# A change to a kernel

A Trainium2 kernel in raw Bass. Each change is traced through the code before it is run; then its result is given, and at the end why.

## The inputs

The reference program's inputs, by name, type and shape:

~~~text
x: float32 [12500, 128]
src: int32 [212500]
dst: int32 [212500]
edge_type_16: int32 [212500]
L0_gnn_weight: float32 [8, 128, 128]
L0_gnn_w_comp: float32 [16, 8]
L0_gnn_h_bias: float32 [128]
L1_gnn_W_neigh: float32 [128, 128]
L1_gnn_W_self: float32 [128, 128]
L1_gnn_b_self: float32 [128]
~~~

## The kernel

This version passes the check below. Parts that the changes do not touch are left out, as marked.

~~~python
import concourse.bass as bass
from concourse import mybir
from contextlib import ExitStack
import math
F32 = mybir.dt.float32
I32 = mybir.dt.int32
ALU = mybir.AluOpType
ACT = mybir.ActivationFunctionType
AX = mybir.AxisListType.X
BF16 = mybir.dt.bfloat16
DVE_ONLY = [mybir.EngineType.DVE]
P = 128
WIN = 16
CPG = 8
UNROLL = 8
SLOTS = 8
AHEAD = 8
WIDE_SLOTS = 4
TPH = 4
QUAD = TPH * P
# ... lines 21 to 27 stand in the diff
EPS = 1e-5
def gnn_kernel(nc, x_in, src, dst, etype, weight, w_comp, h_bias, w_neigh, w_self, b_self, x1_rows, out):
    n_nodes, d = x_in.shape
    (n_edges,) = src.shape
# ... lines 32 to 37 left out
    etiles = -(-n_edges // (P * P))
    chunks = etiles * P
    groups = chunks // CPG
# ... lines 41 to 51 left out
    full_rows = ntiles * P
    nbodies = tiles_p // UNROLL
    assert nodes_p >= n_nodes + WIN and rest_nodes > 0 and tiles_p == TPH * bodies
    last_quad = n_nodes // QUAD
    last_tiles = ntiles - last_quad * TPH
    HALF = UNROLL // 2
    assert full_ntiles == last_quad * TPH + 1
    def done_at(k):
        return groups if k == last_quad else (17 * (k + 1) + 3) // 2
    def front(g):
        return 0 if g < PLAIN else min(FRONT, max(2 * g - 2 - 2 * BEHIND, 0) // 17)
    assert all((max(2 * g - 2 - 2 * BEHIND, 0) * 3856) >> 16 == max(2 * g - 2 - 2 * BEHIND, 0) // 17 for g in range(groups))
# ... lines 64 to 70 stand in the diff
    for q in range(units):
        g0 = (plain_units + q) * UNROLL
        room.append(math.ceil((sum(late_of(g) for g in range(g0, g0 + UNROLL)) + DRIFT) / P))
# ... lines 74 to 79 left out
        before = sum(late_of(g) for g in range(g0, g0 + h))
        after = before + late_of(g0 + h)
# ... lines 82 to 85 left out
    with ctx:
        def sb(name, shape, dt=F32):
            return ctx.enter_context(nc.sbuf_tensor(name, shape, dt))
        def pb(name, shape):
            return ctx.enter_context(nc.psum_tensor(name, shape, F32))
        def sem(name):
            return ctx.enter_context(nc.semaphore(name))
        acc = sb("acc", [P, 2, nodes_p])
        mem = acc[:, :, :].rearrange("p k n -> p (k n)")
# ... lines 95 to 101 left out
        src_t = sb("src_t", [P, chunks + SLOTS * CPG], I32)
        rel_t = sb("rel_t", [P, chunks])
        base = sb("base", [1, chunks], I32)
        span = sb("span", [1, 2], I32)
        ident = sb("ident", [P, P])
        onesm = sb("onesm", [P, P])
        lane_i = sb("lane_i", [P, P], I32)
        lanes = sb("lanes", [P, P])
        lanes_b = sb("lanes_b", [P, P], BF16)
        ones_b = sb("ones_b", [P, P], BF16)
        zeros_b = sb("zeros_b", [P, TPH, widest], BF16)
# ... lines 113 to 117 left out
        thr = sb("thr", [P, etiles + groups])
        padding = sb("padding", [P, etiles])
        expected = sb("expected", [P, etiles])
        lates = sb("lates", [P, etiles])
        lates8 = sb("lates8", [P, etiles])
# ... lines 123 to 128 stand in the diff
        late_b = sb("late_b", [P, UNROLL * CPG], BF16)
        away = sb("away", [P, UNROLL * CPG])
        base_f = sb("base_f", [1, UNROLL * CPG])
        tot_b = sb("tot_b", [UNROLL * CPG, P], BF16)
        dst_1 = sb("dst_1", [P, UNROLL * CPG], I32)
        parts_i = sb("parts_i", [P, TPH, UNROLL * CPG], I32)
# ... lines 135 to 152 left out
        xt = sb("xt", [P, TPH, P])
        rdeg = sb("rdeg", [P, 2, QUAD])
        stats = sb("stats", [P, 2, TPH, 6])
# ... lines 156 to 160 left out
        due = sb("due", [P, etiles])
        late = sb("late", [P, 2])
# ... lines 163 to 170 left out
        work0 = first_layer(chunks).rearrange("p (t e) -> p t e", t=etiles)
# ... lines 172 to 174 left out
        sums = first_layer(2 * CPG * n_bases * WIN)
        zsb = sums.rearrange("p (u c b n) -> p u c b n", u=2, c=CPG, b=n_bases)
        halves = first_layer(2 * 2 * HALF * P)
        eoh = halves[:, 0:2 * HALF * P].rearrange("p (h q e) -> p h q e", h=2, q=HALF)
        erep = halves[:, 2 * HALF * P:2 * 2 * HALF * P].rearrange("p (h q e) -> p h q e", h=2, q=HALF).bitcast(I32)
        wb = first_layer(n_bases * d).rearrange("p (b o) -> p b o", b=n_bases)
        work1 = a.rearrange("p u c b n -> p (u c b n)")[:, 4 * CPG * n_bases * WIN - chunks:4 * CPG * n_bases * WIN].rearrange("p (t e) -> p t e", t=etiles)
        work2 = a.rearrange("p u c b n -> p (u c b n)")[:, 0:chunks].rearrange("p (t e) -> p t e", t=etiles)
        work3 = xt[:, 1, :]
        late_mem = acc[:, 1, 2 * SHIFT:2 * SHIFT + 4 * CPG * REACH]
        oh2 = late_mem.rearrange("p (u c n) -> p u c n", u=4, c=CPG)
        pick_mem = acc[:, 1, 2 * SHIFT + 4 * CPG * REACH:nodes_p].bitcast(BF16)
        to_lane = pick_mem[:, 0:UNROLL * CPG * P].rearrange("p (u c n) -> p u c n", u=UNROLL, c=CPG)
        pick_mem = pick_mem[:, UNROLL * CPG * P:]
        to_col = pick_mem[:, 0:UNROLL * CPG * most].rearrange("p (u x) -> p u x", u=UNROLL)
        pick_mem = pick_mem[:, UNROLL * CPG * most:]
# ... lines 191 to 203 stand in the diff
                  for z in zps]
        lbank = [z[:, 0] for z in zbanks]
        class Sweep:
# ... lines 207 to 223 left out
        class Norm:
            def __init__(self, n):
# ... lines 226 to 232 left out
                self.turned = sem(f"q_turned{n}")
                self.xt_ready = sem(f"q_xt_ready{n}")
                self.product = sem(f"q_product{n}")
                self.deg = sem(f"q_deg{n}")
# ... lines 237 to 239 left out
                self.stats = sem(f"q_stats{n}")
# ... lines 241 to 254 left out
        s_relc = sem("s_relc")
# ... lines 256 to 263 left out
        s_dl = sem("s_dl")
# ... lines 265 to 267 left out
        s_lo = sem("s_lo")
        s_tr = sem("s_tr")
        s_trc = sem("s_trc")
# ... lines 271 to 276 stand in the diff
        quads = [(q, min(TPH, etiles - q)) for q in range(0, etiles, TPH)]
        with nc.Block() as block:
            @block.sync
            def _(sp):
                sp.dma_start(src_i[:, 0, :], src[0:P * P].rearrange("(p e) -> p e", e=P)).then_inc(s_first, 16)
                sp.wait_ge(s_pad, 2)
                for dram, tile, t0 in ((dst, dst_i, 0), (src, src_i, 1)):
# ... lines 284 to 299 left out
            def _(pool):
# ... lines 301 to 305 left out
                nc.gpsimd.memset(ident[:, :], 0.0).then_inc(s_pl, 1)
# ... lines 307 to 310 left out
                nc.gpsimd.memset(src_t[:, chunks:chunks + SLOTS * CPG], 0).then_inc(s_const, 1)
# ... lines 312 to 318 left out
            def _(act):
                act.wait_ge(s_first, 16)
                nc.scalar.copy(work3, src_i[:, 0, :]).then_inc(s_firstf, 1)
                act.wait_ge(s_firstt, 1)
                nc.scalar.copy(idx[:, :, :].rearrange("p s c -> p (s c)"), tps[0][:, 0, 0:SLOTS * CPG]).then_inc(w1.idx_ready, SLOTS)
                act.wait_ge(s_ids, 96)
                nc.scalar.copy(work0, src_i).then_inc(s_srcf, 1)
                act.wait_ge(s_bias, 16)
                parts = [(0, SHIFT, zero), (SHIFT, 2 * SHIFT, bias_col), (2 * SHIFT, nodes_p // 2, zero),
                         (nodes_p // 2, nodes_p, zero)]
                assert len(parts) == len(quads)
                act.wait_ge(s_pad, 3)
                for k, (q, m) in enumerate(quads):
                    act.wait_ge(s_tr, k + 1)
# ... lines 333 to 342 stand in the diff
                nc.vector.memset(src_i[:, etiles - 1, :], 0).then_inc(s_pad, 1)
                nc.vector.memset(zero[:, :], 0.0).then_inc(s_pad, 1)
                nc.vector.memset(onesm[:, :], 1.0)
                nc.vector.memset(epst[:, :], EPS)
# ... lines 347 to 352 stand in the diff
                nc.vector.tensor_scalar(rel_of_p_i[:, :], part_i[:, :], n_rels - 1, None, ALU.bitwise_and).then_inc(s_dl, 1)
                nc.vector.tensor_copy(lanes[:, :], lane_i[:, :]).then_inc(s_dl, 1)
                nc.vector.tensor_copy(part_f[:, 0:1], part_i[:, :]).then_inc(s_dl, 1)
                nc.vector.tensor_scalar(padding[:, :], count_i[:, 0:etiles], float(full_chunks), None,
                                        ALU.is_ge).then_inc(s_dl, 1)
                dve.wait_ge(s_dl, 4)
                nc.vector.tensor_copy(rel_of_p[:, :], rel_of_p_i[:, :])
                nc.vector.tensor_scalar(count_i[:, 0:etiles], count_i[:, 0:etiles], 3, None,
# ... lines 361 to 366 stand in the diff
                                        ALU.add).then_inc(s_dl, 1)
                nc.vector.tensor_scalar(xt[:, 0, :], lanes[:, :], float(P // 2), part_f[:, 1:2], ALU.is_ge,
                                        ALU.is_equal).then_inc(s_dl, 1)
                nc.vector.tensor_scalar(due[:, :], count_i[:, 0:etiles], QUAD / 8.5, -QUAD / 8.5, ALU.mult, ALU.add).then_inc(s_dl, 1)
                dve.wait_ge(s_dl, 10)
                nc.vector.tensor_scalar(count_v[:, :], count_v[:, :], 0.0, 3856.0, ALU.max, ALU.mult).then_inc(s_dl, 1)
                nc.vector.tensor_tensor(tri64[:, :], tri64[:, :], xt[:, 0, :], ALU.mult).then_inc(s_dl, 1)
# ... lines 374 to 376 left out
                nc.vector.tensor_scalar(thr[:, :], count_v[:, :], float(FRONT), float(QUAD), ALU.min,
                                        ALU.mult).then_inc(s_dl, 1)
                dve.wait_ge(s_dl, 14)
# ... lines 380 to 440 stand in the diff
                nc.vector.tensor_tensor(span8, units_in[:, 1, :, 0:UNROLL * CPG - 8],
                                        units_in[:, 1, :, 8:UNROLL * CPG], ALU.subtract).then_inc(s_dl, 1)
                nc.vector.tensor_tensor(gap1, seen[:, 3, 0:P - 1], seen[:, 2, 1:P],
                                        ALU.subtract).then_inc(s_dl, 1)
                nc.vector.tensor_reduce(verdict[0:etiles, 4:5], seen[:, 0, :], AX, ALU.max).then_inc(s_dl, 1)
                nc.vector.tensor_reduce(verdict[0:etiles, 5:6], seen[:, 0, :], AX, ALU.min).then_inc(s_dl, 1)
                dve.wait_ge(s_dl, 40)
                for s in range(1, 9):
                    n = UNROLL * CPG - s
                    nc.vector.tensor_tensor(wide_by[:, s - 1, :, 0:n], units_in[:, 3, :, s:s + n], units_in[:, 2, :, 0:n],
                                            ALU.subtract)
                    last = nc.vector.tensor_tensor(short_of[:, s - 1, :, 0:n], units_in[:, 1, :, 0:n],
                                                   units_in[:, 1, :, s - 1:s - 1 + n], ALU.subtract)
# ... lines 454 to 456 left out
                nc.vector.tensor_reduce(verdict[0:etiles, 3:4], gap1, AX, ALU.max).then_inc(s_dl, 1)
# ... lines 458 to 465 left out
                nc.vector.tensor_reduce(verdict[0:etiles, 7:8], wide_by.rearrange("p s h c -> p (s h c)"), AX,
                                        ALU.max).then_inc(s_dl, 1)
                nc.vector.tensor_scalar(verdict[0:etiles, 4:5], verdict[0:etiles, 4:5], -float(DRIFT), None,
                                        ALU.add).then_inc(s_dl, 1)
                nc.vector.tensor_scalar(verdict[0:etiles, 5:6], verdict[0:etiles, 5:6], -1.0, -float(DRIFT), ALU.mult,
                                        ALU.add).then_inc(s_dl, 1)
                nc.vector.tensor_scalar(verdict[0:etiles, 6:7], verdict[0:etiles, 6:7], float(P), None,
                                        ALU.add).then_inc(s_dl, 1)
                dve.wait_ge(s_dl, 45)
                nc.vector.tensor_scalar(verdict[0:etiles, 7:8], verdict[0:etiles, 7:8], float(P - 1), None,
                                        ALU.add).then_inc(s_dl, 1)
# ... lines 477 to 482 stand in the diff
                    dve.wait_ge(s_rowp, k + 1)
                    nc.vector.tensor_copy(base[0:1, q * P:(q + m) * P].rearrange("p (t e) -> p t e", t=m),
                                          lbank[k % 2][0:1, 0:m, :]).then_inc(s_relc, 1)
                dve.wait_ge(s_relc, 2 * len(quads))
                dve.wait_ge(s_rowp, len(quads) + 1)
                nc.vector.tensor_reduce(flags[0:1, 0:2], lbank[0][0:1, 0:2, :], AX, ALU.max).then_inc(s_dl, 1)
                dve.wait_ge(s_dl, 51)
                nc.vector.tensor_copy(span[0:1, 0:1], flags[0:1, 0:1]).then_inc(s_dl, 1)
                nc.vector.tensor_scalar(flags[0:1, 2:3], flags[0:1, 0:1], float(WIN), None, ALU.is_lt).then_inc(s_dl, 1)
                dve.wait_ge(s_dl, 53)
                nc.vector.scalar_tensor_tensor(out=span[0:1, 1:2], in0=flags[0:1, 1:2], scalar=0.0,
                                               in1=flags[0:1, 2:3], op0=ALU.is_le, op1=ALU.mult).then_inc(s_dl, 1)
# ... lines 495 to 498 left out
            def _(pe):
                pe.wait_ge(s_const, 5)
                pe.wait_ge(s_firstf, 1)
                nc.tensor.transpose(tps[0][:, 0, :], work3, ident[:, :]).then_inc(s_firstt, 1)
# ... lines 503 to 505 left out
                for k, (q, m) in enumerate(quads):
                    if k:
                        pe.wait_ge(s_relc, k)
                    for j in range(m):
                        last = nc.tensor.transpose(tps[1][:, j, :], work2[:, q + j, :], ident[:, :])
                    last.then_inc(s_trr, 1)
                    if k == 0:
# ... lines 513 to 518 stand in the diff
                nc.tensor.matmul(checks[0:etiles, 2, :], lo, ident[:, :], start=True, stop=True)
                nc.tensor.matmul(checks[0:etiles, 3, :], hi, ident[:, :], start=True, stop=True).then_inc(s_chk, 1)
                for k, (q, m) in enumerate(quads):
                    if k >= 2:
                        pe.wait_ge(s_relc, len(quads) + k - 1)
                    for j in range(m):
                        last = nc.tensor.matmul(lbank[k % 2][0:1, j, :], lo[:, q + j:q + j + 1], ident[:, :],
                                                start=True, stop=True)
                    last.then_inc(s_rowp, 1)
                pe.wait_ge(s_relc, 2 * len(quads) - 1)
                pe.wait_ge(s_lo, 3)
                nc.tensor.matmul(lbank[0][0:1, 0, :], wide, ident[:, :], start=True, stop=True)
                nc.tensor.matmul(lbank[0][0:1, 1, :], late[:, 0:1], ident[:, :], start=True, stop=True).then_inc(s_rowp, 1)
                for k, (q, m) in enumerate(quads):
                    if k:
                        pe.wait_ge(s_trc, k)
# ... lines 535 to 540 stand in the diff
        in_order = nc.values_load(span[0:1, 1:2], min_val=0, max_val=1,
                                  skip_runtime_bounds_check_because="a comparison's result")
        def gather_groups(pool, w, table, first=0):
            def body(i, us):
# ... lines 545 to 564 left out
        def stage_first_indices(w):
            for s in range(SLOTS):
                nc.scalar.copy(idx[:, s, :], src_t[:, s * CPG:(s + 1) * CPG]).then_inc(w.idx_ready, 1)
        def stage_indices(w, i, u):
            nc.scalar.copy(idx[:, u % SLOTS, :],
                           src_t[:, bass.ds((i * UNROLL + u + SLOTS) * CPG, CPG)]).then_inc(w.idx_ready, 1)
# ... lines 571 to 576 left out
        def add_group(dve, w, i, u, ready, kinds):
# ... lines 578 to 582 left out
            for c in range(CPG):
# ... lines 584 to 586 left out
                add = nc.vector.tensor_tensor(target, target, yps[u % 2][:, 0:kinds, c, :], ALU.add)
                add.then_inc(w.rmw if c < CPG - 1 else w.group_added, 1)
        def next_sweep(dve, w):
            nc.vector.tensor_scalar(lane[:, :], lane[:, :], float(WIN), None, ALU.add).then_inc(w.moved, 1)
# ... lines 591 to 593 left out
        def load_relations_by_body(sp, w):
# ... lines 595 to 601 left out
            def last_half():
# ... lines 603 to 610 left out
                sp.dma_start(erep[0:part, 1, HALF - 1, :],
                             etype[g0:e0].rearrange("(c e) -> c e", e=P).unsqueeze(1)
                             .to_broadcast([last_group_chunks, n_rels, P])).then_inc(w.relations_in[1], 16)
# ... lines 614 to 624 left out
        def copy_sums(act, w, i, u, indices=True):
            act.wait_ge(w.y_done, i * UNROLL + u + 1)
            act.wait_ge(w.z_done, i * UNROLL + u + 1 + 2)
            nc.scalar.copy(zsb[:, u % 2], zps[u % 2][:, :, :, :]).then_inc(w.z_copied, 1)
            if indices:
                stage_indices(w, i, u)
        def scale_onehot(dve, w, i, u):
            g = i * UNROLL + u
            h = u // HALF
            if u % HALF == 0:
                dve.wait_ge(w.wc_ready, i * 2 + h + 1)
                dve.wait_ge(w.relations_in[h], (i + 1) * 16 * HALF)
                nc.vector.tensor_scalar(eoh[:, h], erep[:, h], rel_of_p[:, 0:1], None,
                                        ALU.is_equal).then_inc(w.eoh_ready, 1)
# ... lines 639 to 776 left out
        n1, n2 = Norm("_o1"), Norm("_o2")
        with nc.If(in_order):
# ... lines 779 to 794 left out
            ruled = sem("ruled")
            step = sem("pick_step")
            loaded1, loaded2 = (n1.loaded, n1.loaded_late), (n2.loaded, n2.loaded_late)
            stored1, stored2 = (n1.stored, n1.stored_late), (n2.stored, n2.stored_late)
            unit_cols = UNROLL * CPG
# ... lines 800 to 824 left out
            turned = {k: banks[bank_of["quad", k]].rearrange("p (t e) -> p t e", t=TPH) for k in range(all_quads)}
# ... lines 826 to 862 left out
            with nc.Block() as block:
# ... lines 864 to 1004 left out
                def _(act):
                    def roots_of(n, k):
                        act.wait_ge(n.stats, k + 1)
# ... lines 1008 to 1019 left out
                    def clear_quad(k):
                        n0 = k * QUAD
                        act.wait_ge(n1.product, k + 1)
                        nc.scalar.copy(mem[:, SHIFT + n0:SHIFT + n0 + QUAD],
                                       zero[:, 0:1].to_broadcast([P, QUAD])).then_inc(n1.zeroed, 1)
                        act.wait_ge(stored1[k % 2], stores(k))
                        nc.scalar.copy(mem[:, 2 * SHIFT + n0:2 * SHIFT + n0 + QUAD],
                                       bias_col[:, 0:1].to_broadcast([P, QUAD])).then_inc(n1.zeroed, 1)
                    for g in range(groups + 6):
                        if g < groups:
                            act.wait_ge(w1.z_done, g + 1)
                            after(act, w1.y_done, g - 1)
                            nc.scalar.copy(zsb[:, g % 2], zps[g % 2][:, :, :, :]).then_inc(w1.z_copied, 1)
# ... lines 1033 to 1039 left out
                    for k in range(all_quads):
                        m = tiles_of(k)
                        act.wait_ge(n2.turned, k + 1)
                        after(act, n2.product, k)
                        nc.scalar.copy(xt[:, 0:m, :], tps[1][:, 0:m, :]).then_inc(n2.xt_ready, 1)
# ... lines 1045 to 1047 left out
                def _(dve):
                    def add_windows(n, k, base_n, sums):
# ... lines 1050 to 1052 left out
                        nc.vector.tensor_tensor(xout[:, k % 2, 0:m], xin[:, k % 2, 0:m], sums[:, 0:m, :],
                                                ALU.add).then_inc(n.added, 1)
                    def quad_stats(n, k):
# ... lines 1056 to 1064 left out
                        last.then_inc(n.stats, 1)
                    def quad_factors(n, k):
# ... lines 1067 to 1070 left out
                        nc.vector.scalar_tensor_tensor(out=shift[:, :], in0=mv[:, :, 0], scalar=-1.0, in1=rstd[:, :],
                                                       op0=ALU.mult, op1=ALU.mult).then_inc(n.factors, 1)
                    def quad_done(k):
                        if k >= 2:
                            dve.wait_ge(stored1[k % 2], stores(k - 2))
                        add_windows(n1, k, 16 * (k // 2 + 1) + (16 if k == last_quad else 0), turned[k])
# ... lines 1077 to 1079 left out
                    def quad_out(k):
                        if k >= 2:
                            dve.wait_ge(stored2[k % 2], 16 * (k // 2))
                        add_windows(n2, k, 32 * (k // 2 + 1) + (16 if k == last_quad else 0), tps[1])
                        quad_stats(n2, k)
                        quad_factors(n2, k)
                    def quad_means(k):
                        m = tiles_of(k)
# ... lines 1088 to 1093 stand in the diff
                    def relations_onehot(m):
                        h = m % 2
                        after(dve, w1.wc_ready, m - 1)
                        dve.wait_ge(w1.relations_in[h], (m // 2 + 1) * 16 * HALF)
                        nc.vector.tensor_scalar(eoh[:, h], erep[:, h], rel_of_p[:, 0:1], None,
                                                ALU.is_equal).then_inc(w1.eoh_ready, 1)
                    def scale(g):
                        m = g // HALF
                        after(dve, rows_read, g - 3)
                        nc.vector.tensor_tensor(
                            oh1[:, g % 4], rel_t[:, g * CPG:(g + 1) * CPG].unsqueeze(2).to_broadcast([P, CPG, WIN]),
                            lane[:, :].unsqueeze(1).to_broadcast([P, CPG, WIN]), ALU.is_equal).then_inc(w1.onehot, 1)
# ... lines 1106 to 1108 left out
                        nc.vector.tensor_tensor(
                            a[:, g % 4], oh1[:, g % 4].unsqueeze(2).to_broadcast([P, CPG, n_bases, WIN]),
                            wcp[:, m % 2, g % HALF, :].rearrange("p (c b) -> p c b", c=CPG).unsqueeze(3)
                            .to_broadcast([P, CPG, n_bases, WIN]), ALU.mult).then_inc(w1.a_ready, 1)
                    def add_sums(g):
# ... lines 1114 to 1119 left out
                        for c in range(CPG):
# ... lines 1121 to 1123 left out
                            add = nc.vector.tensor_tensor(target, target, windows[g][:, first:3, c, :], ALU.add)
                            add.then_inc(w1.rmw if c < CPG - 1 else w1.group_added, 1)
                    half_cols = (groups - PLAIN) * CPG // 2
                    for part in range(2):
                        c0 = PLAIN * CPG + part * half_cols
# ... lines 1129 to 1131 left out
                        nc.vector.tensor_tensor(
# ... lines 1133 to 1135 left out
                            ALU.is_ge).then_inc(marked, 1)
                        dve.wait_ge(marked, 2 * part + 1)
                        nc.vector.scalar_tensor_tensor(out=src_t[:, c0:c0 + half_cols], in0=away_rows,
                                                       scalar=float(full_rows), in1=src_t[:, c0:c0 + half_cols],
                                                       op0=ALU.mult, op1=ALU.add).then_inc(marked, 1)
                    dve.wait_ge(marked, 4)
                    dve.sem_inc(late_seen, 1)
                    nc.vector.memset(mem[:, nodes_p:nodes_p + 2 * SHIFT], 0.0).then_inc(marked, 1)
# ... lines 1144 to 1147 left out
                    for g in range(groups + 4):
# ... lines 1149 to 1152 left out
                        if 2 <= g < groups + 2:
                            add_sums(g - 2)
                        if g in out_at:
# ... lines 1156 to 1162 stand in the diff
                    nc.vector.reciprocal(deg_cols[:, :], deg_cols[:, :]).then_inc(inverse, 1)
                    def late_onehot(j):
                        if j < PLAIN:
                            target = oh1[:, j % 4]
                            rel = rel_t[:, j * CPG:(j + 1) * CPG]
                            wide_by = WIN
                        else:
                            c0 = (j - PLAIN) * CPG
                            dve.wait_ge(picked, in_unit(j * CPG + late_chunks(j) - 1) + 1)
                            target = oh2[:, j % 4]
                            rel = rel_l[:, c0:c0 + CPG]
# ... lines 1174 to 1176 left out
                        nc.vector.tensor_tensor(
                            target[:, 0:real], rel[:, 0:real].unsqueeze(2).to_broadcast([P, real, wide_by]),
                            lanes_p[:, 0:wide_by].unsqueeze(1).to_broadcast([P, real, wide_by]),
                            ALU.is_equal).then_inc(w2.onehot, 1)
                    def add_late(j):
                        real = late_chunks(j)
                        wide_by = WIN if j < PLAIN else REACH
                        bases = base[0:1, j * CPG:j * CPG + real] if j < PLAIN else \
                            base_l[0:1, (j - PLAIN) * CPG:(j - PLAIN) * CPG + real]
                        _, starts = nc.values_load_multi_w_load_instructions(
                            bases, engines=DVE_ONLY, min_val=0, max_val=n_nodes,
# ... lines 1188 to 1190 left out
                        for c in range(real):
                            target = mem[:, bass.ds(starts[c], wide_by)]
                            if c:
                                dve.wait_ge(w2.rmw, j * (CPG - 1) + c)
                            add = nc.vector.tensor_tensor(target, target, late_sums[j % 4][:, c, 0:wide_by], ALU.add)
                            add.then_inc(w2.rmw if c < real - 1 else w2.group_added, 1)
# ... lines 1197 to 1204 stand in the diff
                                                ALU.add).then_inc(step, 1)
                    def keep_totals(q):
                        c0 = (plain_units + q) * unit_cols
                        dve.wait_ge(totalled, q + 1)
                        nc.vector.scalar_tensor_tensor(out=dst_1[:, :], in0=rel_t[:, c0:c0 + unit_cols], scalar=1.0,
                                                       in1=own_base[q % 2], op0=ALU.add, op1=ALU.add).then_inc(step, 1)
                        nc.vector.tensor_scalar(parts_i[:, 0, :], src_t[:, c0:c0 + unit_cols], P - 1, None,
                                                ALU.bitwise_and)
                        nc.vector.tensor_scalar(parts_i[:, 1, :], src_t[:, c0:c0 + unit_cols], 7, None,
                                                ALU.arith_shift_right)
                        nc.vector.tensor_copy(tot_b[:, :], unit_totals[q % 2]).then_inc(totals_kept, 1)
                        dve.wait_ge(step, 8 * q + 3)
                        nc.vector.tensor_scalar(parts_i[:, 2, :], dst_1[:, :], P - 1, None, ALU.bitwise_and)
                        nc.vector.tensor_scalar(parts_i[:, 3, :], dst_1[:, :], 7, None,
                                                ALU.arith_shift_right).then_inc(step, 1)
                    def place(q):
                        dve.wait_ge(placed, q + 1)
                        nc.vector.tensor_tensor(pos_i[:, :], away[:, :], places[q % 2], ALU.add).then_inc(step, 1)
                        dve.wait_ge(step, 8 * q + 5)
                        nc.vector.tensor_scalar(place_i[:, 0, :], pos_i[:, :], P - 1, None, ALU.bitwise_and)
                        nc.vector.tensor_scalar(place_i[:, 1, :], pos_i[:, :], 7, None,
                                                ALU.arith_shift_right).then_inc(step, 1)
                        after(dve, split, q * UNROLL)
                        dve.wait_ge(step, 8 * q + 6)
                        nc.vector.tensor_copy(place_b[:, :, :], place_i[:, :, :]).then_inc(step, 1)
                    def show_parts(q):
                        dve.wait_ge(step, 8 * q + 7)
                        nc.vector.tensor_copy(parts_p, parts_i[:, :, :]).then_inc(step, 1)
                        dve.wait_ge(step, 8 * q + 8)
                    def split_group(q, h):
# ... lines 1235 to 1239 left out
                        nc.vector.tensor_tensor(
                            one_col, place_b[:, 1, at].unsqueeze(2).to_broadcast([P, CPG, many]),
                            lanes_p[:, col0:col0 + many].unsqueeze(1).to_broadcast([P, CPG, many]),
                            ALU.is_equal).then_inc(columned, 1)
# ... lines 1244 to 1247 left out
                        nc.vector.tensor_tensor(
# ... lines 1249 to 1251 left out
                            ALU.mult).then_inc(split, 1)
                    def unpack(q):
# ... lines 1254 to 1256 left out
                        nc.vector.tensor_copy(lows[:, :, 0:n], late_parts[q % 2][:, 0:TPH:2, 0:n]).then_inc(unpacked, 1)
                        dve.wait_ge(unpacked, 5 * q + 1)
                        nc.vector.scalar_tensor_tensor(out=dst_f[:, 0:n], in0=late_parts[q % 2][:, 3, 0:n], scalar=float(P),
                                                       in1=lows[:, 1, 0:n], op0=ALU.mult,
                                                       op1=ALU.add).then_inc(unpacked, 1)
                        nc.vector.scalar_tensor_tensor(out=src_f[:, 0:n], in0=late_parts[q % 2][:, 1, 0:n], scalar=float(P),
                                                       in1=lows[:, 0, 0:n], op0=ALU.mult,
                                                       op1=ALU.add).then_inc(unpacked, 1)
# ... lines 1265 to 1272 left out
                    def unpack_last(q):
# ... lines 1274 to 1277 left out
                        nc.vector.tensor_tensor(rel_l[:, l0:l0 + n], dst_f[:, 0:n], late_base[q % 2][:, 0:n],
                                                ALU.subtract).then_inc(picked, 1)
# ... lines 1280 to 1639 left out
def kernel(**inputs):
# ... lines 1641 to 1650 left out
    n_nodes, d = inputs["x"].shape
    step = P * UNROLL
# ... lines 1653 to 1657 left out
~~~

## The check

Each version is built for the chip and then run in the instruction-level simulator with its race detector on. The run must end, and the outputs must be finite and agree with the reference within bounds. A version can fail by a data race, a semaphore race, a deadlock, NaN or inf, wrong values, a read of memory that it has not written, or a refusal by the build. The simulator fills memory that was never written with NaN and refuses most reads of bytes that still belong to an earlier tile.

## Change 1, to the kernel above

~~~diff
--- before.py
+++ after.py
@@ -21,7 +21,7 @@
 SHIFT = 3 * QUAD
 PLAIN = 24
 BEHIND = 8
-FRONT = 20
+FRONT = 19
 DRIFT = 160
 REACH = 64
 FAR = 65536.0
@@ -64,7 +64,7 @@
     assert all(done_at(front(g) - 1) + BEHIND <= g for g in range(groups) if front(g))
     early_share = 16.0 / 17.0 / n_nodes
     def late_of(g):
-        return P * CPG * (1.0 - early_share * QUAD * front(g))
+        return P * CPG * (16.0 / 17.0 - early_share * QUAD * front(g))
     plain_units = PLAIN // UNROLL
     units = bodies - plain_units
     room, first_col = [], [PLAIN * CPG]
@@ -123,6 +123,9 @@
         verdict = sb("verdict", [P, 8])
         steps = sb("steps", [P, etiles * P])
         part_f = sb("part_f", [P, 2])
+        loops_b = sb("loops_b", [P, chunks], BF16)
+        loop_n = sb("loop_n", [P, etiles])
+        orders = sb("orders", [P, 5])
         idx_l = sb("idx_l", [P, late_cols - PLAIN * CPG + CPG], I32)
         rel_l = sb("rel_l", [P, late_cols - PLAIN * CPG + CPG])
         base_l = sb("base_l", [1, late_cols - PLAIN * CPG + CPG], I32)
@@ -191,13 +194,19 @@
         carried = pick_mem[:, 0:UNROLL * CPG * TPH * most].rearrange("p (u x) -> p u x", u=UNROLL)
         src_i = sums[:, 0:chunks].rearrange("p (t e) -> p t e", t=etiles).bitcast(I32)
         dst_i = halves[:, 0:chunks].rearrange("p (t e) -> p t e", t=etiles).bitcast(I32)
-        lo = stats[:, 0, :, :].rearrange("p a b -> p (a b)")[:, 0:etiles]
+        lo_and_end = stats[:, 0, :, :].rearrange("p a b -> p (a b)")[:, 0:etiles + 1]
+        lo = lo_and_end[:, 0:etiles]
+        flat = steps[:, :].rearrange("p (t e) -> p t e", t=etiles)
+        apart = halves[:, 0:chunks].rearrange("p (t e) -> p t e", t=etiles)
+        scratch = sums[:, 0:chunks]
+        next_chunk, next_tile = xt[:, 2, :], xt[:, 3, :]
         hi = stats[:, 1, :, :].rearrange("p a b -> p (a b)")[:, 0:etiles]
         wide = mv[:, 0, 0:1]
         zps = [pb(f"zps{i}", [P, CPG, n_bases, WIN]) for i in range(2)]
         yps = [pb(f"yps{i}", [P, 4, CPG, WIN]) for i in range(2)]
         ybank = [y[:, :, :, :].rearrange("p k c n -> p (k c n)") for y in yps]
         checks = ybank[0].rearrange("p (k e) -> p k e", k=TPH)
+        next_lo = ybank[1][:, 0:etiles]
         tps = [pb(f"tps{i}", [P, TPH, P]) for i in range(2)]
         wcp = tps[0][:, :, :].rearrange("p t e -> p (t e)").rearrange("p (h q k) -> p h q k", h=2, q=HALF)
         zbanks = [z[:, :, :, :].rearrange("p c b n -> p (c b n)").rearrange("p (k t e) -> p k t e", k=2, t=TPH)
@@ -271,6 +280,10 @@
         s_rowp = sem("s_rowp")
         s_tot = sem("s_tot")
         s_chk = sem("s_chk")
+        s_next = sem("s_next")
+        s_order = sem("s_order")
+        s_loops = sem("s_loops")
+        s_loopc = sem("s_loopc")
         table_in = sem("table_in")
         table = nc.dram_tensor("x_x1_rows", (2 * full_rows, 2 * d), F32, kind="Internal").ap()
         deg_rows = nc.dram_tensor("deg_rows", (1, nodes_p), F32, kind="Internal").ap()
@@ -333,10 +346,14 @@
                     nc.scalar.copy(src_t[:, q * P:(q + m) * P], tps[0][:, 0:m, :]).then_inc(s_trc, 1)
                     b0, b1, fill = parts[k]
                     nc.scalar.copy(acc[:, 0, b0:b1], fill[:, 0:1].to_broadcast([P, b1 - b0])).then_inc(s_set, 1)
+                for k, (q, m) in enumerate(quads):
+                    act.wait_ge(s_loops, k + 1)
+                    nc.scalar.copy(loops_b[:, q * P:(q + m) * P], tps[1][:, 0:m, :]).then_inc(s_loopc, 1)
                 act.wait_ge(s_dl, 1)
                 nc.scalar.activation(std[:, 0:1], onesm[:, 0:1], ACT.Sqrt).then_inc(s_al, 1)
                 act.wait_ge(s_al, 1)
                 act.wait_ge(s_set, len(quads))
+                act.wait_ge(s_loopc, len(quads))
             @block.vector
             def _(dve):
                 nc.vector.memset(dst_i[:, etiles - 1, :], int(FAR)).then_inc(s_pad, 1)
@@ -347,6 +364,7 @@
                 nc.vector.memset(ones_b[:, :], 1.0)
                 nc.vector.memset(zeros_b[:, :, :], 0.0)
                 nc.vector.memset(zrow[:, :], 0.0)
+                nc.vector.memset(lo_and_end[:, etiles:etiles + 1], float(n_nodes))
                 dve.wait_ge(s_const, 6)
                 nc.vector.tensor_copy(lane[:, :], lane_i[:, 0:WIN])
                 nc.vector.tensor_copy(lanes_b[:, :], lane_i[:, :])
@@ -361,6 +379,8 @@
                                         ALU.arith_shift_right).then_inc(s_dl, 1)
                 nc.vector.tensor_scalar(part_f[:, 1:2], part_f[:, 0:1], float(P // 2), None, ALU.is_ge).then_inc(s_dl, 1)
                 nc.vector.tensor_scalar(tri_b[:, :], lanes[:, :], part_f[:, 0:1], None, ALU.is_gt)
+                nc.vector.tensor_scalar(next_chunk, lanes[:, :], 1.0, part_f[:, 0:1], ALU.add, ALU.is_equal)
+                nc.vector.tensor_scalar(next_tile, lanes[:, :], 1.0 - P, part_f[:, 0:1], ALU.add, ALU.is_equal)
                 nc.vector.tensor_scalar(tri64[:, :], lanes[:, :], part_f[:, 0:1], None, ALU.is_ge).then_inc(s_dl, 1)
                 dve.wait_ge(s_dl, 7)
                 nc.vector.tensor_scalar(count_v[:, :], count_i[:, :], 2.0, -2.0 - 2.0 * BEHIND, ALU.mult,
@@ -380,61 +400,77 @@
                 nc.vector.scalar_tensor_tensor(out=thr[:, :], in0=count_i[:, :], scalar=float(PLAIN), in1=thr[:, :],
                                                op0=ALU.is_ge, op1=ALU.mult).then_inc(s_dl, 1)
                 dve.wait_ge(s_dl, 15)
-                nc.vector.tensor_scalar(expected[:, :], thr[:, 0:etiles], -early_share * P, float(P), ALU.mult,
+                nc.vector.tensor_scalar(expected[:, :], thr[:, 0:etiles], -early_share * P, P * 16.0 / 17.0, ALU.mult,
                                         ALU.add).then_inc(s_dl, 1)
                 dve.wait_ge(s_ids, 96)
                 nc.vector.tensor_reduce(lo, dst_i, AX, ALU.min).then_inc(s_dl, 1)
-                nc.vector.tensor_copy(work1, dst_i).then_inc(s_dl, 1)
+                nc.vector.tensor_scalar(work1, dst_i, float(n_nodes), None, ALU.min).then_inc(s_dl, 1)
                 dve.wait_ge(s_dl, 18)
                 nc.vector.tensor_scalar(lo, lo, float(n_nodes), None, ALU.min).then_inc(s_lo, 1)
                 dve.wait_ge(s_lo, 1)
                 nc.vector.tensor_tensor(work2, work1, lo.unsqueeze(2).to_broadcast([P, etiles, P]),
                                         ALU.subtract).then_inc(s_relf, 1)
                 dve.wait_ge(s_srcf, 1)
-                nc.vector.tensor_tensor(steps[:, :].rearrange("p (t e) -> p t e", t=etiles), work0,
-                                        thr[:, 0:etiles].unsqueeze(2).to_broadcast([P, etiles, P]), ALU.is_ge).then_inc(s_dl, 1)
-                nc.vector.scalar_tensor_tensor(out=xt[:, 0, :], in0=work1[:, etiles - 1, :], scalar=FAR,
+                nc.vector.tensor_tensor(apart, work0, thr[:, 0:etiles].unsqueeze(2).to_broadcast([P, etiles, P]),
+                                        ALU.is_ge).then_inc(s_dl, 1)
+                nc.vector.scalar_tensor_tensor(out=xt[:, 0, :], in0=work1[:, etiles - 1, :], scalar=float(n_nodes),
                                                in1=work1[:, etiles - 1, :], op0=ALU.is_lt, op1=ALU.mult).then_inc(s_dl, 1)
                 nc.vector.tensor_reduce(hi[:, 0:etiles - 1], work1[:, 0:etiles - 1, :], AX, ALU.max).then_inc(s_dl, 1)
+                nc.vector.tensor_tensor(flat[:, :, 0:P - 1], work1[:, :, 1:P], work1[:, :, 0:P - 1],
+                                        ALU.subtract).then_inc(s_order, 1)
+                dve.wait_ge(s_next, 1)
+                nc.vector.tensor_tensor(flat[:, :, P - 1], next_lo, work1[:, :, P - 1], ALU.subtract).then_inc(s_order, 1)
                 dve.wait_ge(s_dl, 21)
-                nc.vector.tensor_reduce(lates[:, :], steps[:, :].rearrange("p (t e) -> p t e", t=etiles), AX,
-                                        ALU.add).then_inc(s_dl, 1)
+                nc.vector.tensor_reduce(lates[:, :], apart, AX, ALU.add).then_inc(s_dl, 1)
                 nc.vector.tensor_reduce(hi[:, etiles - 1:etiles], xt[:, 0, :], AX, ALU.max).then_inc(s_dl, 1)
+                dve.wait_ge(s_order, 2)
+                nc.vector.tensor_reduce(loop_n[:, :], flat, AX, ALU.add).then_inc(s_order, 1)
                 dve.wait_ge(s_dl, 23)
+                dve.wait_ge(s_order, 3)
+                nc.vector.tensor_tensor(lates[:, :], lates[:, :], loop_n[:, :], ALU.subtract).then_inc(s_order, 1)
+                dve.wait_ge(s_order, 4)
                 nc.vector.scalar_tensor_tensor(out=lates8[:, :], in0=padding[:, :], scalar=float(P), in1=lates[:, :],
                                                op0=ALU.mult, op1=ALU.add).then_inc(s_dl, 1)
                 dve.wait_ge(s_dl, 24)
-                nc.vector.scalar_tensor_tensor(out=lates[:, :], in0=padding[:, :], scalar=28.0, in1=lates[:, :],
+                nc.vector.scalar_tensor_tensor(out=lates[:, :], in0=padding[:, :], scalar=20.0, in1=lates[:, :],
                                                op0=ALU.mult, op1=ALU.add).then_inc(s_dl, 1)
                 dve.wait_ge(s_dl, 25)
                 nc.vector.tensor_tensor(lates[:, :], lates[:, :], expected[:, :], ALU.subtract).then_inc(s_tot, 1)
                 dve.wait_ge(s_tot, 1)
-                nc.vector.tensor_tensor(steps[:, 0:etiles * (P - 1)].rearrange("p (t e) -> p t e", t=etiles),
-                                        work1[:, :, 0:P - 1], work1[:, :, 1:P], ALU.subtract).then_inc(s_dl, 1)
+                nc.vector.tensor_tensor(apart, work0, work1, ALU.not_equal).then_inc(s_dl, 1)
                 nc.vector.tensor_tensor(expected[:, :], hi, due[:, :], ALU.subtract).then_inc(s_dl, 1)
                 nc.vector.tensor_tensor(due[:, :], due[:, :], lo, ALU.subtract).then_inc(s_dl, 1)
                 nc.vector.tensor_tensor(padding[:, :], hi, lo, ALU.subtract).then_inc(s_dl, 1)
                 dve.wait_ge(s_dl, 29)
-                nc.vector.tensor_reduce(verdict[:, 0:1], steps[:, 0:etiles * (P - 1)], AX, ALU.max).then_inc(s_dl, 1)
-                nc.vector.tensor_reduce(verdict[:, 1:2], due[:, :], AX, ALU.max).then_inc(s_dl, 1)
+                nc.vector.tensor_reduce(orders[:, 0:1], steps[:, :], AX, ALU.max).then_inc(s_dl, 1)
+                nc.vector.tensor_reduce(orders[:, 1:2], due[:, :], AX, ALU.max).then_inc(s_dl, 1)
                 nc.vector.tensor_reduce(verdict[:, 3:4], expected[:, :], AX, ALU.max).then_inc(s_dl, 1)
                 nc.vector.tensor_reduce(wide, padding[:, :], AX, ALU.max).then_inc(s_lo, 1)
+                nc.vector.tensor_tensor(apart, apart, flat, ALU.mult).then_inc(s_order, 1)
+                nc.vector.tensor_reduce(orders[:, 3:4], steps[:, :], AX, ALU.min).then_inc(s_order, 1)
+                dve.wait_ge(s_order, 6)
+                nc.vector.tensor_reduce(orders[:, 4:5], apart.rearrange("p t e -> p (t e)"), AX, ALU.max).then_inc(s_order, 1)
                 dve.wait_ge(s_dl, 32)
-                nc.vector.tensor_scalar(verdict[:, 2:3], verdict[:, 3:4], -float(SHIFT - WIN - 2 * QUAD), None,
+                nc.vector.tensor_scalar(orders[:, 0:1], orders[:, 0:1], -1.0, None, ALU.add).then_inc(s_order, 1)
+                nc.vector.tensor_scalar(orders[:, 3:4], orders[:, 3:4], -1.0, None, ALU.mult).then_inc(s_order, 1)
+                nc.vector.tensor_scalar(orders[:, 2:3], verdict[:, 3:4], -float(SHIFT - WIN - 2 * QUAD), None,
                                         ALU.add).then_inc(s_dl, 1)
                 dve.wait_ge(s_dl, 33)
-                nc.vector.tensor_reduce(late[:, 0:1], verdict[:, 0:3], AX, ALU.max).then_inc(s_dl, 1)
+                dve.wait_ge(s_order, 9)
+                nc.vector.tensor_reduce(late[:, 0:1], orders[:, :], AX, ALU.max).then_inc(s_dl, 1)
+                dve.wait_ge(s_dl, 34)
+                nc.vector.tensor_tensor(late[0:1, 0:1], late[0:1, 0:1], lo[0:1, 0:1], ALU.max).then_inc(s_order, 1)
                 for k, (q, m) in enumerate(quads):
                     dve.wait_ge(s_trr, k + 1)
                     nc.vector.tensor_copy(rel_t[:, q * P:(q + m) * P].rearrange("p (t e) -> p t e", t=m),
                                           tps[1][:, 0:m, :]).then_inc(s_relc, 1)
                 dve.wait_ge(s_chk, 1)
-                seen = steps[0:etiles, 2 * P:6 * P].rearrange("p (k e) -> p k e", k=TPH)
+                seen = scratch[0:etiles, 2 * P:6 * P].rearrange("p (k e) -> p k e", k=TPH)
                 units_in = seen.rearrange("p k (h c) -> p k h c", h=2)
                 nc.vector.tensor_copy(seen, checks[0:etiles, :, :]).then_inc(s_dl, 1)
                 dve.wait_ge(s_dl, 35)
-                span8 = steps[0:etiles, 0:P - 16].rearrange("p (h c) -> p h c", h=2)
-                gap1 = steps[0:etiles, 6 * P:7 * P - 1]
+                span8 = scratch[0:etiles, 0:P - 16].rearrange("p (h c) -> p h c", h=2)
+                gap1 = scratch[0:etiles, 6 * P:7 * P - 1]
                 wide_by = xout.rearrange("p s t f -> p (s t f)")[0:etiles, 0:8 * P].rearrange("p (s h c) -> p s h c", s=8, h=2)
                 short_of = xin.rearrange("p s t f -> p (s t f)")[0:etiles, 0:8 * P].rearrange("p (s h c) -> p s h c", s=8, h=2)
                 nc.vector.memset(wide_by, -FAR).then_inc(s_dl, 1)
@@ -477,6 +513,7 @@
                 dve.wait_ge(s_dl, 49)
                 nc.vector.tensor_reduce(late[0:etiles, 1:2], verdict[0:etiles, 3:8], AX, ALU.max).then_inc(s_dl, 1)
                 dve.wait_ge(s_dl, 50)
+                dve.wait_ge(s_order, 10)
                 nc.vector.tensor_tensor(late[0:etiles, 0:1], late[0:etiles, 0:1], late[0:etiles, 1:2],
                                         ALU.max).then_inc(s_lo, 1)
                 for k, (q, m) in enumerate(quads):
@@ -513,6 +550,10 @@
                         for j in range(m):
                             last = nc.tensor.transpose(tps[0][:, j, :], work0[:, q + j, :], ident[:, :])
                         last.then_inc(s_tr, 1)
+                    if k == 0:
+                        nc.tensor.matmul(next_lo, next_chunk, lo, start=True, stop=False)
+                        nc.tensor.matmul(next_lo, next_tile, lo_and_end[:, 1:etiles + 1], start=False,
+                                         stop=True).then_inc(s_next, 1)
                 pe.wait_ge(s_tot, 1)
                 nc.tensor.matmul(checks[0:etiles, 0, :], lates[:, :], tri64[:, :], start=True, stop=True)
                 nc.tensor.matmul(checks[0:etiles, 1, :], lates8[:, :], tri64[:, :], start=True, stop=True)
@@ -535,6 +576,14 @@
                         for j in range(m):
                             last = nc.tensor.transpose(tps[0][:, j, :], work0[:, q + j, :], ident[:, :])
                         last.then_inc(s_tr, 1)
+                pe.wait_ge(s_order, 2)
+                pe.wait_ge(s_relc, len(quads))
+                for k, (q, m) in enumerate(quads):
+                    if k:
+                        pe.wait_ge(s_loopc, k)
+                    for j in range(m):
+                        last = nc.tensor.transpose(tps[1][:, j, :], flat[:, q + j, :], ident[:, :])
+                    last.then_inc(s_loops, 1)
         nc.all_engine_barrier()
         span_v = nc.values_load(span[0:1, 0:1], min_val=0, max_val=n_nodes - 1,
                                 skip_runtime_bounds_check_because="a difference of two node numbers")
@@ -1088,6 +1137,11 @@
                         after(dve, n2.product, k)
                         dve.wait_ge(loaded2[k % 2], 32 * (k // 2 + 1) + (16 if k == last_quad else 0))
                         dve.wait_ge(w2.group_added, final_group(k) + 1)
+                        dve.wait_ge(n2.turned, k + 1)
+                        own = mem[:, k * QUAD:k * QUAD + m * P]
+                        nc.vector.tensor_tensor(own, own, tps[1][:, 0:m, :].rearrange("p t e -> p (t e)"),
+                                                ALU.add).then_inc(n2.deg, 1)
+                        dve.wait_ge(n2.deg, k + 1)
                         nc.vector.tensor_tensor(stage[:, 0:m].rearrange("p t e -> p (t e)"),
                                                 mem[:, k * QUAD:k * QUAD + m * P], rdeg[:, k % 2, 0:m * P],
                                                 ALU.mult).then_inc(n2.staged, 1)
@@ -1156,7 +1210,10 @@
                             quad_done(out_at[g])
                     dve.wait_ge(n1.zeroed, 2 * all_quads)
                     nc.vector.tensor_copy(lanes_p, lanes[:, :]).then_inc(ruled, 1)
-                    dve.wait_ge(ruled, 1)
+                    nc.vector.scalar_tensor_tensor(out=rel_t[:, 0:PLAIN * CPG], in0=loops_b[:, 0:PLAIN * CPG],
+                                                   scalar=float(4 * WIN), in1=rel_t[:, 0:PLAIN * CPG], op0=ALU.mult,
+                                                   op1=ALU.add).then_inc(ruled, 1)
+                    dve.wait_ge(ruled, 2)
                     dve.wait_ge(degrees_in, 16)
                     nc.vector.tensor_scalar(deg_cols[:, :], deg_cols[:, :], 1.0, None, ALU.max).then_inc(inverse, 1)
                     dve.wait_ge(inverse, 1)
@@ -1197,8 +1254,9 @@
                     done = 0
                     def mark_late(q):
                         c0 = (plain_units + q) * unit_cols
-                        nc.vector.tensor_scalar(late_b[:, :], src_t[:, c0:c0 + unit_cols], float(full_rows), None,
-                                                ALU.is_ge).then_inc(step, 1)
+                        nc.vector.scalar_tensor_tensor(out=late_b[:, :], in0=src_t[:, c0:c0 + unit_cols],
+                                                       scalar=float(full_rows), in1=loops_b[:, c0:c0 + unit_cols],
+                                                       op0=ALU.is_ge, op1=ALU.subtract).then_inc(step, 1)
                         nc.vector.tensor_copy(base_f[0:1, :], base[0:1, c0:c0 + unit_cols]).then_inc(bases_kept, 1)
                         dve.wait_ge(step, 8 * q + 1)
                         nc.vector.tensor_scalar(away[:, :], late_b[:, :], -float(P * P), float(P * P), ALU.mult,
~~~

### Trace

1. Hunks in order.
- `FRONT` goes from 20 to 19. `late_of` uses 16/17.
- New SBUF: `loops_b` [P, chunks] bf16, `loop_n`, `orders`.
- New views: `lo_and_end`, `flat` on `steps`, `apart` on `halves`, `scratch` on `sums`, `next_chunk` and `next_tile` on `xt`, `next_lo` on `ybank[1]`.
- New semaphores: `s_next`, `s_order`, `s_loops`, `s_loopc`.
- ACT copies transposed `flat` from `tps[1]` to `loops_b`.
- DVE computes steps, loop counts and a new verdict.
- PE adds two matmuls and a last transpose pass.
- `quad_means` adds `tps[1]` into `mem`, counted on `n2.deg`.
- `rel_t` of the PLAIN groups gets +64 on loops. `late_b` subtracts loops.

2. Shapes. `assert len(parts) == len(quads)` gives four quads, so etiles is 13 to 16. `stats[:, 0]` holds 24 columns and `lo_and_end` takes at most 17. `apart` needs at most 2048 columns, and `halves` has 2*2*4*128 = 2048. `L0_gnn_weight` is [8, 128, 128], so n_bases is 8 and `sums` has 2048. All fit.

3. Is the neighbour matmul right? `next_chunk` is 1 where lane+1 == p, so output row m gets `lo[m+1, t]`. `next_tile` is 1 only at lane 127, p 0, so row 127 gets `lo[0, t+1]`; at the last tile it gets the memset n_nodes. The first matmul has `start=True` and the second has `start=False` on the same 13 to 16 columns, so the group accumulates as the Trainium skill's PSUM page describes. Nothing else opens a group in `ybank[1]` then; `checks` is `ybank[0]`.

4. Do those operands precede PE? The DVE writes `next_chunk`, `next_tile` and the end column before its `s_dl` waits of 7 and later. `lo` finishes before `wait_ge(s_lo, 1)`, and `s_relf` follows. PE's transposes of `work2` need that `s_relf`; the wait is in omitted lines just above the loop. The new matmuls stand behind those transposes.

5. Deadlock at `s_next`? At k = 0 PE has no `s_relc` wait. It transposes `work2`, then `work0`, which needs `s_srcf` from ACT, and then increments `s_next`. The DVE waits for `s_next` after `s_srcf` itself. Only k = 1 and later need `s_relc`, which the DVE gives later. No cycle.

6. Count `s_order`: 1 body of `flat`, 2 its last column, 3 `loop_n`, 4 `lates`, 5 `apart` times `flat`, 6 minimum, 7 `orders[4]`, 8 `orders[0]`, 9 `orders[3]`, 10 `late`. Waits 2, 3, 4, 6, 9 and 10 each stand after their increments and before the reader. `s_dl`: 16, 17, 18; 19 to 21; 22, 23; 24; 25; 26 to 29; 30 to 32; 33; 34; 35 for `seen`. These match the waits kept. `s_lo` still ends at 3.

7. Do aliases overwrite live data? `apart` covers `dst_i`, whose readers `lo` and `work1` closed at `wait_ge(s_dl, 18)`. The second write of `apart` follows `s_dl` 22, waited as 23. `scratch` covers `src_i`, last read by ACT's copy before `s_srcf`, which the DVE waited for. In this block `steps` is no longer scratch, so PE's late transposes read intact `flat` after `s_order` 2.

8. Loop transposes: PE waits `s_relc >= 4`, so the DVE has read `tps[1]` for the last time. Trip k = 1 waits `s_loopc` 1 and trip 3 waits 3; ACT waits `s_loops` 1 to 4. ACT first needs four `s_tr`, and PE gives those before this pass. `wait_ge(s_loopc, len(quads))` and the barrier close `loops_b`.

9. Verdict values. A padded edge has dst n_nodes, so its step is 0; the last real edge steps by 1. `orders` demands steps of 0 or 1 and src == dst at each step; `lo[0,0]` demands that dst starts at 0. Valid steps are exact in bf16. Anything else takes the other branch, so the changed 20.0 and DRIFT test can affect the branch taken rather than the values, as far as printed lines show.

10. Front: for 19, 2g-18 >= 323 gives g = 171; `done_at(18)` is 163, plus 8 is 171. The assert holds. The front trails dst, so a self-loop is always marked late, and subtracting it yields 0 or 1. In PLAIN groups rel+64 matches none of 16 lanes; `ruled` 2 precedes the readers.

11. `quad_means`: `wait_ge(n2.turned, k + 1)` puts x1 transposed in `tps[1]` before the read, and `n2.deg` k+1 orders the sum before `stage`. Can PE overwrite `tps[1]` with the product first? The product needs `staged`, which now comes after the add; whether a self matmul starts on `xt_ready` alone is in omitted lines. Whether `quad_means(k)` precedes `quad_out(k-1)`, which could deadlock, is omitted too, as is any other user of `n2.deg`.

12. ACT's `nc.scalar.copy(xt..., tps[1]...)` waits on the same `n2.turned`, so ACT and the DVE may read one bank together. The skill's PSUM page says colliding reads raise an error on silicon. Both are reads, so no data hazard exists in the ordinary sense; whether the simulator reports the pair is not shown. This stays open.

13. Space: `loops_b` adds about 3.3 KiB per partition, while `late_of` falls by about 60 edges per group for most groups, shrinking the late columns. The total cannot be formed.

14. Nothing printed fails with certainty. The riskiest access is the `own` add from `tps[1]`, ordered after its producer by `dve.wait_ge(n2.turned, k + 1)`; its ordering against the product and ACT's read leaves a race as the main alternative. The forecast is a pass.

Verdict before the run: it passes the check (chance of passing: 64 in 100).

### Result

The version failed with a data race.

~~~text
PsumBankConflict: PSUM bank conflict (core 0): Activation READ(tps1) and the earlier DVE READ(tps1) both use PSUM bank 7, partitions 0-31, and nothing orders them: the earlier instruction is DVE instruction #2819 and engine Activation is only synchronized with DVE instructions through #2810.
Prior Instruction I-27799 : DVE TensorTensor wait:S[q_turned_o2]>=1 out=[dt.float32@acc_set:[[26624, 128], [1, 512]]] in=[dt.float32@acc_set:[[26624, 128], [1, 512]], dt.float32@tps1_set:[[512, 128], [1, 512]]] op=AluOpType.add  update:S[q_deg_o2]++1
Current Instruction I-10184 : ACT TensorCopy wait:S[q_turned_o2]>=1 out=[dt.float32@xt_set:[[512, 128], [1, 512]]] in=[dt.float32@tps1_set:[[512, 128], [1, 512]]]  update:S[q_xt_ready_o2]++1
~~~

## Trying a fix

Step 12 found it: ACT's copy into `xt` and the DVE's `own` add both wait only for `q_turned_o2` >= 1 and read `tps1`, bank 7. Reading `xt` after `n2.xt_ready` removes the DVE's read of the bank, covering step 11's product race too.

~~~diff
--- before.py
+++ after.py
@@ -1138,7 +1138,7 @@
                         dve.wait_ge(loaded2[k % 2], 32 * (k // 2 + 1) + (16 if k == last_quad else 0))
                         dve.wait_ge(w2.group_added, final_group(k) + 1)
-                        dve.wait_ge(n2.turned, k + 1)
+                        dve.wait_ge(n2.xt_ready, k + 1)
                         own = mem[:, k * QUAD:k * QUAD + m * P]
-                        nc.vector.tensor_tensor(own, own, tps[1][:, 0:m, :].rearrange("p t e -> p (t e)"),
+                        nc.vector.tensor_tensor(own, own, xt[:, 0:m, :].rearrange("p t e -> p (t e)"),
                                                 ALU.add).then_inc(n2.deg, 1)
                         dve.wait_ge(n2.deg, k + 1)
~~~

ACT's copy holds the same values, and `n2.xt_ready` k + 1 orders it before the add. The next overwrite of `xt` waits for `n2.product`, likely behind `staged` and so behind the add. No space or new count is added. The remaining risks are a wait cycle between the DVE's order of `quad_means` and `quad_out` and ACT's left-out lines, another user of `n2.deg`, and a later fault so far hidden. Chance of passing: 77 in 100.

The patched version passed the check.

The run confirms that this conflict is gone and that no wait cycle or second fault shows in the check; the patched version was not run on a chip. The patch cures the fault: the `own` add now takes the same values from SBUF. It gives up starting the add before ACT's copy has finished. Step 11 left the product race open, so "step 11's product race" is a possible race, not one shown. That the next overwrite of `xt` comes after the add rests on left-out lines; the run reported no race there. A wait on `n2.deg` before ACT's copy is another place, untried.

## Why change 1 failed

The rule that decides the case is in the message, and the Trainium skill's PSUM page agrees: two engines must be kept apart per bank and 32-partition quadrant, reads against reads included. A common wait on the producer orders each reader after the transposes, but not one reader after the other. Before the change `quad_means` read no PSUM, so ACT's copy needed no order against it.

A chip would be harmed whenever the reads overlap: the page measured `PSUM_COLLISION` for a ScalarE read with a VectorE read and mostly wrong data in colliding reads. This kernel on a chip was not run.

The trace in hindsight. The forecast of the trace was wrong. Step 12 found the exact pair, then weakened it with "Both are reads, so no data hazard exists in the ordinary sense" and left it open. Step 14 listed it only as part of the main alternative and forecast a pass. The assumption was that a read against a read might not count, although the PSUM page that step 12 itself cites treats reads alike.

The printed lines pointed to the fault: the ACT copy and the new add carry the same wait on `n2.turned`, and no printed wait of either names the semaphore that the other increments. Only a wait in left-out lines, such as those that call `quad_means`, could have ordered them, and the message shows that none does. Step 14 gave this too little weight.

Step 13 gives `loops_b` as about 3.3 KiB. With step 2's range of 13 to 16 tiles, the size is 3.25 to 4 KiB. It also leaves out that `FRONT = 19` raises the late share again once `front(g)` reaches its cap. Neither point affects the result, and the patched version passed with both changes in place.

To carry over. When a change adds a read or write of a PSUM bank that another engine also accesses in the same 32-partition quadrant, check that waits order the two accesses, directly or through a chain of other instructions. A shared wait on the bank's producer does not order two reads, and on trn2 they can collide.
